# A change to a kernel

A Trainium2 kernel in raw Bass. Each change is traced through the code before it is run; then its result is given, and at the end why.

## The inputs

From the reference program:

~~~python
kernel_name = 'mk_cond_resid_d4_seqx_r4_45e015'
~~~

The reference program's inputs, by name, type and shape:

~~~text
x: float32 [2, 1024, 256]
cond_1024: float32 [2, 256]
L0_cond_W_q: float32 [256, 256]
L0_cond_b_q: float32 [256]
L0_cond_W_kv: float32 [256, 512]
L0_cond_b_kv: float32 [512]
L0_cond_no_op_k: float32 [1, 16, 1, 16]
L0_cond_no_op_v: float32 [1, 16, 1, 16]
L0_cond_W_proj: float32 [256, 256]
L0_cond_b_proj: float32 [256]
L1_cond_router_w: float32 [8, 256]
L1_cond_router_t_w: float32 [8, 256]
L1_cond_router_bias: float32 [8]
L1_cond_sw1: float32 [512, 256]
L1_cond_sw3: float32 [512, 256]
L1_cond_sw2: float32 [256, 512]
L1_cond_rw1: float32 [8, 128, 256]
L1_cond_rw2: float32 [8, 256, 128]
L2_cond_weight_matrix: float32 [512, 256]
L2_cond_W_proj: float32 [256, 256]
L2_cond_b_proj: float32 [256]
L3_cond_Wx: float32 [256, 1024]
L3_cond_Wh: float32 [256, 1024]
L3_cond_b: float32 [1024]
~~~

## The kernel

This version passes the check below. Parts that the changes do not touch are left out, as marked.

~~~python
from contextlib import ExitStack
import concourse.bass as bass
from concourse import mybir
F32 = mybir.dt.float32
ALU = mybir.AluOpType
ACT = mybir.ActivationFunctionType
AX = mybir.AxisListType
P = 128
B, T, D = 2, 1024, 256
C = D // P
HEADS = 16
HS = 512
MS = HS // P
E = 8
G4 = 4 * D
TOP_K = 2
EPS = 1e-9
CT = 256
CHUNKS = T // CT
NT = B * CT
Q = NT // P
# ... lines 22 to 34 stand in the diff
    for name, width in (("cond", C * B), ("b_q", C), ("b_kv", 2 * C), ("no_k", C), ("no_v", C),
                        ("b_proj", C), ("b_proj2", C), ("router", C * E), ("router_t", C * E),
                        ("router_bias", E), ("head", C * HEADS), ("before", E * E), ("ident", 16)):
        SMALL[name] = (at, at + width)
# ... lines 39 to 46 stand in the diff
            return ctx.enter_context(nc.sbuf_tensor(name, shape, F32))
        def sem(name):
            return ctx.enter_context(nc.semaphore(name))
        xz_dram = nc.dram_tensor("xz_scratch", (B, T, G4), F32).ap()
        comb_dram = nc.dram_tensor("comb_scratch", (CHUNKS, NT * E), F32).ap()
        small_sb = sb("small_sb", [P, N_SMALL])
# ... lines 53 to 63 stand in the diff
        wx_sb = sb("wx_sb", [P, C, G4])
        wh_sb = sb("wh_sb", [P, C, G4])
# ... lines 66 to 78 left out
        before = part("before", "p (e f) -> p e f", e=E)
        ident = part("ident")
        stream = sb("stream", [P, C, B, T])
# ... lines 82 to 94 left out
        x1 = sb("x1", [P, C, NT])
        x2 = sb("x2", [P, C, NT])
        x3 = sb("x3", [P, C, NT])
# ... lines 98 to 102 left out
        s_top = sb("s_top", [P, Q, E])
        top = sb("top", [P, Q, E])
        den = sb("den", [P, Q])
        den_eps = sb("den_eps", [P, Q])
        den_inv = sb("den_inv", [P, Q])
        den_ok = sb("den_ok", [P, Q])
        inv_ok = sb("inv_ok", [P, Q])
        half_bad = sb("half_bad", [P, Q])
        comb_a = sb("comb_a", [P, Q, E])
        comb_b = sb("comb_b", [P, Q, E])
        comb = sb("comb", [P, Q, E])
# ... lines 114 to 123 stand in the diff
        bank = [ctx.enter_context(nc.psum_tensor(f"bank{n}", [P, 512], F32)) for n in range(8)]
        t_if_b = bank[3][:, 0:3 * HC].rearrange("p (g c r) -> p g c r", g=3, r=32)
        t_c_b = bank[4][:, 0:HC].rearrange("p (c r) -> p c r", r=32)
        cell_b = bank[5][:, 0:4 * C * B].rearrange("p (v q k) -> p v q k", v=2, k=2)
        g_pairs = bank[6][:, 0:4 * C * B].rearrange("p (v q k) -> p v q k", v=2, k=2)
# ... lines 129 to 136 stand in the diff
        heads_made = sem("heads_made")
        u_made = sem("u_made")
# ... lines 139 to 141 left out
        rep_made = sem("rep_made")
        d_made = sem("d_made")
# ... lines 144 to 149 stand in the diff
        comb_out = sem("comb_out")
        comb_stored = sem("comb_stored")
        comb_in = sem("comb_in")
        up_made = sem("up_made")
        sig_out = sem("sig_out")
        gated_out = sem("gated_out")
        shared_out = sem("shared_out")
        hid_made = sem("hid_made")
        gelu_out = sem("gelu_out")
        expert_out = sem("expert_out")
        moe_made = sem("moe_made")
        x2_out = sem("x2_out")
        lin_made = sem("lin_made")
        x3_out = sem("x3_out")
        x3_kept = sem("x3_kept")
        xz_made = sem("xz_made")
        xz_out = sem("xz_out")
        xz_stored = [sem(f"xz_stored{q}") for q in range(Q)]
# ... lines 168 to 170 left out
        t_if = sem("t_if")
        t_c = sem("t_c")
        t_o = sem("t_o")
# ... lines 174 to 177 left out
        cell = sem("cell")
        cell_tanh = sem("cell_tanh")
        hid = sem("hid")
        staged_clear = sem("staged_clear")
# ... lines 182 to 252 stand in the diff
            act.dma_start(wu_sb[:], wu).then_inc(w_in["wu"], 16)
            act.dma_start(stream[:, :, :, :], x).then_inc(x_in, 16)
            act.wait_ge(small_in, 16)
            act.wait_ge(u_made, 1)
            for m in range(C):
                nc.scalar.activation(u_act[:, m, :], bank[4][:, m * B:(m + 1) * B], ACT.Gelu,
                                     bias=b_proj2[:, m:m + 1]).then_inc(u_out, 1)
            act.wait_ge(setup_out, 5)
            with act.Fori(0, CHUNKS) as i:
                act.wait_ge(d_made, i + 1)
                for b in range(B):
                    nc.scalar.activation(w1[:, b, :], bank[0][0:HEADS, b * CT:(b + 1) * CT], ACT.Sigmoid,
                                         bias=score_b[:, b:b + 1]).then_inc(w1_out, 1)
# ... lines 266 to 295 stand in the diff
                return ap.unsqueeze(2).to_broadcast([P, C, B])
# ... lines 297 to 300 left out
            nc.vector.tensor_tensor(kv[:, :, :], bank[0][:, 0:2 * C * B].rearrange("p (m b) -> p m b", b=B),
                                    b_kv.unsqueeze(2).to_broadcast([P, 2 * C, B]), ALU.add).then_inc(kv_out, 1)
# ... lines 303 to 307 left out
            for dst, src in ((k_heads, k_diff), (v_heads, v_diff)):
                for m in range(C):
                    nc.vector.tensor_tensor(dst[:, m, :, :],
                                            head[:, m, :].unsqueeze(1).to_broadcast([P, B, HEADS]),
                                            src[:, m, :].unsqueeze(2).to_broadcast([P, B, HEADS]),
                                            ALU.mult).then_inc(heads_made, 1)
# ... lines 314 to 318 left out
            nc.vector.tensor_tensor(attn_b[:, :], bank[2][:, 8:8 + C], b_proj, ALU.add).then_inc(setup_out, 1)
# ... lines 320 to 324 left out
                                  bank[5][:, 0:C * B]).then_inc(setup_out, 1)
# ... lines 326 to 331 stand in the diff
                        out=x1[:, c, :].rearrange("p (b t) -> p b t", b=B),
                        in0=bank[1 + c][:, :].rearrange("p (b t) -> p b t", b=B), scalar=attn_b[:, c:c + 1],
                        in1=stream[:, c, :, bass.ds(i * CT, CT)], op0=ALU.add, op1=ALU.add).then_inc(x1_out, 1)
                steps = 11
                done = [0]
                def step(ins):
                    done[0] += 1
                    ins.then_inc(top_step, 1)
                    dve.wait_ge(top_step, i * steps + done[0])
                rivals = sel[:, :, :].unsqueeze(2).to_broadcast([P, Q, E, E])
                own = sel[:, :, :].unsqueeze(3).to_broadcast([P, Q, E, E])
# ... lines 343 to 350 left out
                step(nc.vector.tensor_reduce(rank[:, :, :], beats[:, :, :, :], AX.X, ALU.add))
                nc.vector.tensor_scalar(top[:, :, :], rank[:, :, :], float(TOP_K), None, ALU.is_lt)
                step(nc.vector.scalar_tensor_tensor(out=s_top[:, :, :], in0=rank[:, :, :], scalar=float(TOP_K),
                                                    in1=s_all[:, :, :], op0=ALU.is_lt, op1=ALU.mult))
                step(nc.vector.tensor_reduce(den[:, :], s_top[:, :, :], AX.X, ALU.add))
                nc.vector.tensor_scalar(den_ok[:, :], den[:, :], EPS, None, ALU.is_gt)
                step(nc.vector.tensor_scalar(den_eps[:, :], den[:, :], EPS, None, ALU.add))
                nc.vector.tensor_scalar(half_bad[:, :], den_ok[:, :], -1.0 / TOP_K, 1.0 / TOP_K, ALU.mult, ALU.add)
                step(nc.vector.reciprocal(den_inv[:, :], den_eps[:, :]))
                nc.vector.tensor_tensor(comb_b[:, :, :], top[:, :, :],
                                        half_bad[:, :].unsqueeze(2).to_broadcast([P, Q, E]), ALU.mult)
# ... lines 362 to 415 stand in the diff
                    dve.wait_ge(z_c, now)
                    nc.vector.transpose(bank[4][:, 0:HC], bank[1][:, 0:HC]).then_inc(t_c, 1)
                    dve.wait_ge(a_if, now)
                    dve.wait_ge(cell, now)
                    nc.vector.tensor_tensor(if_act[:, par, 0, :, 1], if_act[:, par, 1, :, 0],
                                            cell_b[:, 1 - par, :, 1], ALU.mult).then_inc(kept, 1)
                    dve.wait_ge(z_o, now)
                    nc.vector.transpose(bank[3][:, 2 * HC:3 * HC], bank[2][:, 0:HC]).then_inc(t_o, 1)
                    dve.wait_ge(a_c, now)
                    dve.wait_ge(kept, now)
                    nc.vector.tensor_tensor_scan(cell_b[:, par, :, :].rearrange("p q k -> p (q k)"),
                                                 g_pairs[:, par, :, :].rearrange("p q k -> p (q k)"),
                                                 if_act[:, par, 0, :, :].rearrange("p q k -> p (q k)"), 0.0,
                                                 ALU.mult, ALU.add).then_inc(cell, 1)
                    dve.wait_ge(cell_tanh, now)
                    dve.wait_ge(a_o, now)
                    if u == 0:
# ... lines 433 to 438 stand in the diff
            pe.wait_ge(w_in["wproj2"], 16)
            for m in range(C):
                for c in range(C):
                    last = nc.tensor.matmul(bank[4][:, m * B:(m + 1) * B], wproj2_sb[:, c, m * P:(m + 1) * P],
                                            cond[:, c, :], start=(c == 0), stop=(c == C - 1))
            last.then_inc(u_made, 1)
            pe.wait_ge(w_in["wkv"], 16)
            for m in range(2 * C):
                for c in range(C):
                    last = nc.tensor.matmul(bank[0][:, m * B:(m + 1) * B], wkv_sb[:, c, m * P:(m + 1) * P],
                                            cond[:, c, :], start=(c == 0), stop=(c == C - 1))
            last.then_inc(kv_made, 1)
            pe.wait_ge(w_in["wq"], 16)
            pe.wait_ge(heads_made, 2 * C)
            for c in range(C):
                for m in range(C):
                    last = nc.tensor.matmul(bank[1][:, c * B * HEADS:(c + 1) * B * HEADS],
# ... lines 456 to 458 left out
            last.then_inc(setup_made, 1)
# ... lines 460 to 463 left out
            pe.wait_ge(w_in["wproj"], 16)
            for c in range(C):
                for m in range(C):
                    last = nc.tensor.matmul(bank[2][:, 8 + c:9 + c], wproj_sb[:, m, c * P:(c + 1) * P],
                                            no_v[:, m:m + 1], start=(m == 0), stop=(m == C - 1))
            last.then_inc(setup_made, 1)
            for b in range(B):
                for m in range(C):
                    last = nc.tensor.matmul(bank[3][0:HEADS, b * D:(b + 1) * D], v_heads[:, m, b, :],
                                            wproj_sb[:, m, :], start=(m == 0), stop=(m == C - 1))
            last.then_inc(setup_made, 1)
            pe.wait_ge(w_in["wu"], 16)
            pe.wait_ge(u_out, C)
            for c in range(C):
                for m in range(C):
                    last = nc.tensor.matmul(bank[5][:, c * B:(c + 1) * B], wu_sb[:, m, c * P:(c + 1) * P],
                                            u_act[:, m, :], start=(m == 0), stop=(m == C - 1))
            last.then_inc(setup_made, 1)
# ... lines 482 to 484 left out
            with pe.Fori(0, CHUNKS) as i:
                for b in range(B):
                    for c in range(C):
                        last = nc.tensor.matmul(bank[0][0:HEADS, b * CT:(b + 1) * CT], score_w[:, c, b, :],
                                                stream[:, c, b, bass.ds(i * CT, CT)],
                                                start=(c == 0), stop=(c == C - 1))
                last.then_inc(d_made, 1)
                pe.wait_ge(w1_out, i * B + B)
                for c in range(C):
                    for b in range(B):
                        last = nc.tensor.matmul(bank[1 + c][:, b * CT:(b + 1) * CT],
                                                value_w[:, b, c * P:(c + 1) * P], w1[:, b, :],
                                                start=True, stop=True)
                    last.then_inc(attn_made, 1)
                pe.wait_ge(x1_out, i * C + C)
                for q in range(Q):
                    for c in range(C):
                        nc.tensor.matmul(bank[3][:, q * E:(q + 1) * E], x1[:, c, q * P:(q + 1) * P],
                                         router[:, c, :], start=(c == 0), stop=False)
                    for c in range(C):
# ... lines 505 to 571 stand in the diff
                        pe.wait_ge(staged_in[n], both)
                    for z, g0, g1, _, taken in groups:
                        pe.wait_ge(taken, now)
                        for j in range(J):
                            last = nc.tensor.matmul(
                                z[32 * j:32 * j + B, 0:(g1 - g0) * HC].rearrange("p (g m) -> p g m", m=HC),
                                ident[:, k:k + HU + 1:HU], staged_v[:, n, g0:g1, j, :],
# ... lines 579 to 584 stand in the diff
                            for j in range(J):
                                last = nc.tensor.matmul(
                                    z[32 * j:32 * j + B, 0:(g1 - g0) * HC].rearrange("p (g m) -> p g m", m=HC),
# ... lines 588 to 594 stand in the diff
    import concourse.bacc as bacc
    from concourse.bass_utils import run_bass_kernel_spmd
    a = {k: np.asarray(v) for k, v in inputs.items()}
    def fold_rows(w):
        n = w.shape[1]
        return w.reshape(4, 2, 32, n).transpose(0, 2, 1, 3).reshape(P, C, n)
    def fold_cols(w):
        n = w.shape[0]
        return w.reshape(n, 4, 2, 32).transpose(0, 2, 1, 3).reshape(n, D)
    def plain_rows(w):
        return w.reshape(-1, P, w.shape[1]).transpose(1, 0, 2)
# ... lines 606 to 609 left out
    before = (np.arange(E)[None, :] < np.arange(E)[:, None]).astype(f).reshape(1, E * E)
    parts = {
# ... lines 612 to 614 left out
        "no_k": vector(a["L0_cond_no_op_k"].reshape(-1)),
        "no_v": vector(a["L0_cond_no_op_v"].reshape(-1)),
        "b_proj": fold_rows(a["L0_cond_b_proj"].reshape(D, 1)),
        "b_proj2": vector(a["L2_cond_b_proj"]),
        "router": fold_rows(a["L1_cond_router_w"].T),
        "router_t": fold_rows(a["L1_cond_router_t_w"].T),
        "router_bias": np.broadcast_to(a["L1_cond_router_bias"][None, :], (P, E)),
        "head": plain_rows(heads),
# ... lines 623 to 639 stand in the diff
        "wx": fold_rows(a["L3_cond_Wx"]),
        "wh": fold_rows(a["L3_cond_Wh"]),
        "bias_z": np.broadcast_to(a["L3_cond_b"][None, :], (P, G4)),
# ... lines 643 to 645 left out
    for name in _INS:
        v = np.ascontiguousarray(arrays[name])
        feed[f"in_{name}"] = v
        args.append(nc.dram_tensor(f"in_{name}", v.shape, mybir.dt.from_np(v.dtype), kind="ExternalInput").ap())
    args.append(nc.dram_tensor("out_y", (P, C, B, T), F32, kind="ExternalOutput").ap())
# ... lines 651 to 655 left out
~~~

## The check

Each version is built for the chip and then run in the instruction-level simulator with its race detector on. The run must end, and the outputs must be finite and agree with the reference within bounds. A version can fail by a data race, a semaphore race, a deadlock, NaN or inf, wrong values, a read of memory that it has not written, or a refusal by the build. The simulator fills memory that was never written with NaN and refuses most reads of bytes that still belong to an earlier tile.

## Change 1, to the kernel above

~~~diff
--- before.py
+++ after.py
@@ -22,13 +22,24 @@
 HALVES = CT // P
 XZ_COLS = 512
 NXZ = Q * (G4 // XZ_COLS)
+Q_ORDER = tuple(range(0, Q, HALVES)) + tuple(q for q in range(Q) if q % HALVES)
+LIN_BANKS = (4, 7)
 U = 8
 ITERS = T // U
 HU = U // 2
 J = 4
 HC = D // J
 GI, GF, GO, GC = 0, 1, 2, 3
-STORES = 8
+CITERS = CT // U
+STORES = 2
+UPS = 2 * MS + E
+UNITS = MS + E
+OUTS = UNITS // 2
+JOBS = UPS + C * OUTS
+GATE_ITERS = 2
+REST_ITERS = CITERS - JOBS - GATE_ITERS
+DOWN = 2 * UPS
+assert HU == Q and C == 2 and REST_ITERS > 0
 SMALL = {}
 def _pack_small():
     at = 0
@@ -39,8 +50,7 @@
         at += width
     return at
 N_SMALL = _pack_small()
-def cond_stack_kernel(nc, x, small, wkv, wq, wproj, sw1, sw3, sw2, rw1, rw2, wu, we, wproj2, wx, wh,
-                      bias_z, y):
+def cond_stack_kernel(nc, x, small, wkv, wq, wproj, moe, wu, we, wproj2, wx, wh, bias_z, y):
     ctx = ExitStack()
     with ctx:
         def sb(name, shape):
@@ -53,11 +63,7 @@
         wkv_sb = sb("wkv_sb", [P, C, 2 * D])
         wq_sb = sb("wq_sb", [P, C, D])
         wproj_sb = sb("wproj_sb", [P, C, D])
-        sw1_sb = sb("sw1_sb", [P, C, HS])
-        sw3_sb = sb("sw3_sb", [P, C, HS])
-        sw2_sb = sb("sw2_sb", [P, MS, D])
-        rw1_sb = sb("rw1_sb", [P, E, C, P])
-        rw2_sb = sb("rw2_sb", [P, E, D])
+        moe_sb = sb("moe_sb", [P, 2 * JOBS, P])
         wu_sb = sb("wu_sb", [P, C, D])
         we_sb = sb("we_sb", [P, C, D])
         wproj2_sb = sb("wproj2_sb", [P, C, D])
@@ -114,10 +120,11 @@
         comb_all = sb("comb_all", [P, NT, E])
         sig = sb("sig", [P, 2, NT])
         gated = sb("gated", [P, 2, NT])
-        shared = sb("shared", [P, MS, NT])
-        expert = sb("expert", [P, E, NT])
+        gate_in = sb("gate_in", [P, NT])
+        hidden = sb("hidden", [P, UNITS, NT])
         xz_sb = sb("xz_sb", [P, Q, G4])
         staged = sb("staged", [P, 2, 4, D])
+        blocks = sb("blocks", [P, 2, P])
         h_ring = sb("h_ring", [P, U, C, B])
         if_act = sb("if_act", [P, 2, 2, C * B, 2])
         o_act = sb("o_act", [P, 2, C * B])
@@ -129,8 +136,8 @@
         c_tanh = bank[6][:, 4 * C * B:6 * C * B].rearrange("p (v q) -> p v q", v=2)
         small_in = sem("small_in")
         x_in = sem("x_in")
-        w_in = {n: sem(f"{n}_in") for n in ("wkv", "wq", "wproj", "sw1", "sw3", "sw2", "rw1", "rw2", "wu",
-                                            "we", "wproj2", "wx", "wh", "bias_z")}
+        w_in = {n: sem(f"{n}_in") for n in ("wkv", "wq", "wproj", "up", "down", "wu", "we", "wproj2",
+                                            "wx", "wh", "bias_z")}
         kv_made = sem("kv_made")
         kv_out = sem("kv_out")
         diff_made = sem("diff_made")
@@ -144,6 +151,7 @@
         w1_out = sem("w1_out")
         attn_made = sem("attn_made")
         x1_out = sem("x1_out")
+        x1_kept = sem("x1_kept")
         route_made = sem("route_made")
         s_out = sem("s_out")
         top_step = sem("top_step")
@@ -182,71 +190,137 @@
         staged_in = [sem(f"staged_in{n}") for n in range(2)]
         staged_used = [sem(f"staged_used{n}") for n in range(2)]
         added = sem("added")
+        block_in = [sem(f"block_in{n}") for n in range(2)]
+        block_used = [sem(f"block_used{n}") for n in range(2)]
+        job_taken = sem("job_taken")
+        side_sig = sem("side_sig")
+        side_gated = sem("side_gated")
+        side_gelu = sem("side_gelu")
         y_stored = sem("y_stored")
         block = ctx.enter_context(nc.Block())
         @block.sync
         def _(sp):
             sp.dma_start(small_sb[:, :], small).then_inc(small_in, 16)
             for name, dst, src in (("wkv", wkv_sb, wkv), ("wq", wq_sb, wq), ("wproj", wproj_sb, wproj),
-                                   ("sw1", sw1_sb, sw1), ("sw3", sw3_sb, sw3), ("rw1", rw1_sb, rw1),
-                                   ("sw2", sw2_sb, sw2), ("rw2", rw2_sb, rw2), ("we", we_sb, we),
+                                   ("up", moe_sb[:, 0:DOWN, :], moe[:, 0:DOWN, :]),
+                                   ("down", moe_sb[:, DOWN:, :], moe[:, DOWN:, :]), ("we", we_sb, we),
                                    ("wx", wx_sb, wx), ("bias_z", bias_z_sb, bias_z), ("wh", wh_sb, wh)):
                 sp.dma_start(dst[:], src).then_inc(w_in[name], 16)
             with sp.Fori(0, CHUNKS) as i:
                 sp.wait_ge(comb_out, i + 1)
                 sp.dma_start(comb_dram[bass.ds(i, 1), :].rearrange("a (q p e) -> p (a q) e", q=Q, e=E),
                              comb[:, :, :]).then_inc(comb_stored, 16)
-                sp.wait_ge(comb_stored, i * 16 + 16)
+            sp.wait_ge(comb_stored, 16 * (CHUNKS + 1))
+            def spread(m):
                 sp.dma_start(comb_all[:, :, :].rearrange("p n e -> p (n e)"),
-                             comb_dram[bass.ds(i, 1), :].partition_broadcast(P).rearrange("p a n -> p (a n)")
+                             comb_dram[bass.ds(m, 1), :].partition_broadcast(P).rearrange("p a n -> p (a n)")
                              ).then_inc(comb_in, 16)
+            def gate_inputs(m):
+                rows = [sp.snap(m * CT + half * P) for half in range(HALVES)]
+                tiles = [sp.snap(m * NXZ + 2 * (at + 1)) for at in range(Q)]
+                for at, q in enumerate(Q_ORDER):
+                    b, half = q // HALVES, q % HALVES
+                    sp.wait_ge(xz_out, tiles[at])
+                    if half == 0:
+                        for n in range(2):
+                            sp.dma_start(staged[b * HU:(b + 1) * HU, n, :, :].rearrange("p g d -> p (g d)"),
+                                         xz_sb[n * HU:(n + 1) * HU, q, :]).then_inc(staged_in[n], 16)
+                    sp.dma_start(xz_dram[b, bass.ds(rows[half], P), :],
+                                 xz_sb[:, q, :]).then_inc(xz_stored[q], 16)
+            def gate_inputs_stored(m):
+                stored = sp.snap(m * 16 + 32)
                 for q in range(Q):
-                    b, half = q // HALVES, q % HALVES
-                    sp.wait_ge(xz_out, i * NXZ + 2 * (q + 1))
-                    sp.dma_start(xz_dram[b, bass.ds(i * CT + half * P, P), :],
-                                 xz_sb[:, q, :]).then_inc(xz_stored[q], 16)
-            def stage(step, n):
+                    sp.wait_ge(xz_stored[q], stored)
+            def stage(used, n, at):
+                sp.wait_ge(staged_used[n], used)
                 for b in range(B):
                     sp.dma_start(staged[b * HU:(b + 1) * HU, n, :, :].rearrange("p g d -> p (g d)"),
-                                 xz_dram[b, bass.ds(step, HU), :]).then_inc(staged_in[n], 16)
-            for q in range(Q):
-                sp.wait_ge(xz_stored[q], 16 * (CHUNKS + 1))
+                                 xz_dram[b, bass.ds(at, HU), :]).then_inc(staged_in[n], 16)
+            def bring(used, n, block_):
+                sp.wait_ge(block_used[n], used)
+                sp.dma_start(blocks[:, n, :], moe_sb[:, bass.ds(block_, 1), :].rearrange("p a n -> p (a n)")
+                             ).then_inc(block_in[n], 16)
+            def rounds(i, first, length, job=None):
+                with sp.Fori(0, length) as k:
+                    at = [sp.snap(i * CT + k * U + (first * U + U + n * HU)) for n in range(2)]
+                    used = sp.snap(i * CITERS + k + (first + 1))
+                    if job is not None:
+                        jobs = sp.snap(i * JOBS + k + (job + 1))
+                        block_ = [sp.snap(k * 2 + (2 * job + n)) for n in range(2)]
+                    for n in range(2):
+                        stage(used, n, at[n])
+                        if job is not None:
+                            bring(jobs, n, block_[n])
+            per_store = CITERS // STORES
+            def store(i, piece):
+                at, count = sp.snap(i * CT + piece * per_store * U), sp.snap(
+                    i * CITERS + ((piece + 1) * per_store + 1))
+                sp.wait_ge(added, count)
+                sp.dma_start(y[:, :, :, bass.ds(at, per_store * U)],
+                             stream[:, :, :, bass.ds(at, per_store * U)]).then_inc(y_stored, 16)
+            spread(0)
+            sp.wait_ge(w_in["up"], 16)
+            for n in range(2):
+                bring(1, n, n)
             sp.wait_ge(staged_clear, 1)
-            for n in range(2):
-                stage(n * HU, n)
-            per_store = ITERS // STORES
-            def store(at, first):
-                sp.wait_ge(added, first + 1)
-                sp.dma_start(y[:, :, :, bass.ds(at, T // STORES)],
-                             stream[:, :, :, bass.ds(at, T // STORES)]).then_inc(y_stored, 16)
-            with sp.Fori(0, STORES - 1) as o:
-                with sp.Fori(0, per_store) as k:
-                    for n in range(2):
-                        sp.wait_ge(staged_used[n], o * per_store + k + 1)
-                        stage((o * per_store + k + 1) * U + n * HU, n)
-                store(o * (T // STORES), (o + 1) * per_store)
-            with sp.Fori(0, per_store - 1) as k:
+            gate_inputs(0)
+            with sp.Fori(0, CHUNKS - 1) as i:
+                chunk_, scaled = sp.snap(i + 1), sp.snap(i * E + E)
+                gate_inputs_stored(i)
+                sp.wait_ge(w_in["down"], 16)
+                sp.wait_ge(expert_out, scaled)
+                spread(chunk_)
+                assert per_store == UPS
+                rounds(i, 0, UPS, 1)
+                store(i, 0)
+                rounds(i, UPS, GATE_ITERS)
+                rounds(i, UPS + GATE_ITERS, C * OUTS - 1, UPS + 1)
+                jobs = sp.snap(i * JOBS + (JOBS + 1))
                 for n in range(2):
-                    sp.wait_ge(staged_used[n], k + (STORES - 1) * per_store + 1)
-                    stage((k + (STORES - 1) * per_store + 1) * U + n * HU, n)
-            store((STORES - 1) * (T // STORES), ITERS)
-            sp.wait_ge(y_stored, 16 * STORES)
+                    bring(jobs, n, n)
+                rounds(i, CITERS - REST_ITERS - 1, REST_ITERS)
+                store(i, 1)
+                used = sp.snap(i * CITERS + CITERS)
+                for n in range(2):
+                    sp.wait_ge(staged_used[n], used)
+                gate_inputs(i + 1)
+            gate_inputs_stored(CHUNKS - 1)
+            for piece in range(STORES):
+                rounds(CHUNKS - 1, piece * per_store, per_store - piece)
+                store(CHUNKS - 1, piece)
+            sp.wait_ge(y_stored, 16 * STORES * CHUNKS)
         @block.gpsimd
         def _(pool):
             pool.sem_inc(x3_kept, 1)
             for q in range(Q):
                 pool.sem_inc(xz_stored[q], 16)
             pool.sem_inc(added, 1)
+            pool.sem_inc(comb_stored, 16)
+            pool.sem_inc(x1_kept, 1)
+            for n in range(2):
+                pool.sem_inc(block_used[n], 1)
+            pool.sem_inc(job_taken, 1)
             pool.memset(staged[:, :, :, :], 0.0).then_inc(staged_clear, 1)
             with pool.Fori(0, CHUNKS) as i:
-                pool.wait_ge(x3_out, i * (C * B) + C * B)
+                pool.wait_ge(x1_out, i * C + C)
                 pool.tensor_copy(stream[:, :, :, bass.ds(i * CT, CT)],
+                                 x1[:, :, :].rearrange("p c (b t) -> p c b t", b=B)).then_inc(x1_kept, 1)
+            def keep(m):
+                pool.wait_ge(x3_out, m * (C * B) + C * B)
+                pool.tensor_copy(stream[:, :, :, bass.ds(m * CT, CT)],
                                  x3[:, :, :].rearrange("p c (b t) -> p c b t", b=B)).then_inc(x3_kept, 1)
-            with pool.Fori(0, ITERS) as i:
-                pool.wait_ge(hid, i * U + U + 1)
-                out = stream[:, :, :, bass.ds(i * U, U)].rearrange("p c b t -> p (c b) t")
+            def add(it):
+                pool.wait_ge(hid, it * U + U + 1)
+                out = stream[:, :, :, bass.ds(it * U, U)].rearrange("p c b t -> p (c b) t")
                 pool.tensor_tensor(out, out, h_ring[:, :, :, :].rearrange("p u c b -> p (c b) u"),
                                    ALU.add).then_inc(added, 1)
+            keep(0)
+            with pool.Fori(0, CHUNKS - 1) as i:
+                with pool.Fori(0, CITERS) as k:
+                    add(i * CITERS + k)
+                keep(i + 1)
+            with pool.Fori(0, CITERS) as k:
+                add(k + (CHUNKS - 1) * CITERS)
         @block.scalar
         def _(act):
             act.dma_start(wproj2_sb[:], wproj2).then_inc(w_in["wproj2"], 16)
@@ -266,30 +340,51 @@
                 act.wait_ge(route_made, i + 1)
                 nc.scalar.activation(s_all[:, :, :].rearrange("p q e -> p (q e)"), bank[3][:, 0:Q * E],
                                      ACT.Sigmoid).then_inc(s_out, 1)
-                for m in range(MS):
-                    act.wait_ge(up_made, i * MS + m + 1)
-                    if m >= 2:
-                        act.wait_ge(gated_out, i * MS + m - 1)
-                    nc.scalar.activation(sig[:, m % 2, :], bank[4 + 2 * (m % 2)][:, :],
-                                         ACT.Sigmoid).then_inc(sig_out, 1)
-                for e in range(E):
-                    act.wait_ge(hid_made, i * E + e + 1)
-                    nc.scalar.activation(expert[:, e, :], bank[e % 4][:, :], ACT.Gelu).then_inc(gelu_out, 1)
-            act.preload_act_table_set("sigmoid_and_others")
-            with act.Fori(0, ITERS) as i:
-                count = [act.snap(i * U + u + 1) for u in range(U + 1)]
+            for m in range(MS):
+                act.wait_ge(up_made, m + 1)
+                if m >= 2:
+                    act.wait_ge(gated_out, m - 1)
+                nc.scalar.activation(sig[:, m % 2, :], bank[4 + 2 * (m % 2)][:, :],
+                                     ACT.Sigmoid).then_inc(sig_out, 1)
+            for e in range(E):
+                act.wait_ge(hid_made, e + 1)
+                nc.scalar.activation(hidden[:, MS + e, :], bank[e % 4][:, :], ACT.Gelu).then_inc(gelu_out, 1)
+            def steps(it, side=None):
+                begun = [act.snap(it * U + u + 2) for u in range(U)]
                 for u in range(U):
-                    par = u % 2
-                    act.wait_ge(t_if, count[u + 1])
+                    if side and u in side:
+                        side[u]()
+                    par, now = u % 2, begun[u]
+                    act.wait_ge(t_if, now)
                     nc.scalar.activation(if_act[:, par, :, :, 0], t_if_b[:, 0:2, :, 0:B],
                                          ACT.Sigmoid).then_inc(a_if, 1)
-                    act.wait_ge(t_c, count[u + 1])
+                    act.wait_ge(t_c, now)
                     nc.scalar.activation(g_pairs[:, par, :, 1], t_c_b[:, :, 0:B], ACT.Tanh).then_inc(a_c, 1)
-                    act.wait_ge(t_o, count[u + 1])
+                    act.wait_ge(t_o, now)
                     nc.scalar.activation(o_act[:, par, :], t_if_b[:, 2, :, 0:B], ACT.Sigmoid).then_inc(a_o, 1)
-                    act.wait_ge(cell, count[u + 1])
+                    act.wait_ge(cell, now)
                     nc.scalar.activation(c_tanh[:, par, :], cell_b[:, par, :, 1],
                                          ACT.Tanh).then_inc(cell_tanh, 1)
+            act.preload_act_table_set("sigmoid_and_others")
+            with act.Fori(0, CHUNKS - 1) as i:
+                with act.Fori(0, MS) as m:
+                    def side_sigmoid():
+                        act.wait_ge(job_taken, i * UPS + m * 2 + 2)
+                        nc.scalar.activation(sig[:, 0, :], gate_in[:, :], ACT.Sigmoid).then_inc(side_sig, 1)
+                    steps(i * CITERS + m * 2)
+                    steps(i * CITERS + m * 2 + 1, {0: side_sigmoid})
+                with act.Fori(0, E) as k:
+                    steps(i * CITERS + k + 2 * MS)
+                def side_gelus():
+                    act.wait_ge(job_taken, i * UPS + UPS + 1)
+                    nc.scalar.activation(hidden[:, MS:UNITS, :], hidden[:, MS:UNITS, :],
+                                         ACT.Gelu).then_inc(side_gelu, 1)
+                    act.preload_act_table_set("sigmoid_and_others")
+                steps(i * CITERS + UPS, {0: side_gelus})
+                with act.Fori(0, CITERS - UPS - 1) as k:
+                    steps(i * CITERS + k + (UPS + 1))
+            with act.Fori(0, CITERS) as k:
+                steps(k + (CHUNKS - 1) * CITERS)
         @block.vector
         def _(dve):
             def pairs(ap):
@@ -326,6 +421,7 @@
             dve.wait_ge(setup_out, 5)
             dve.wait_ge(x_in, 16)
             with dve.Fori(0, CHUNKS) as i:
+                dve.wait_ge(x1_kept, i + 1)
                 for c in range(C):
                     dve.wait_ge(attn_made, i * C + c + 1)
                     nc.vector.scalar_tensor_tensor(
@@ -362,54 +458,67 @@
                 step(nc.vector.tensor_tensor(inv_ok[:, :], den_inv[:, :], den_ok[:, :], ALU.mult))
                 step(nc.vector.tensor_tensor(comb_a[:, :, :], s_top[:, :, :],
                                              inv_ok[:, :].unsqueeze(2).to_broadcast([P, Q, E]), ALU.mult))
+                dve.wait_ge(comb_stored, i * 16 + 16)
                 nc.vector.tensor_tensor(comb[:, :, :], comb_a[:, :, :], comb_b[:, :, :],
                                         ALU.add).then_inc(comb_out, 1)
                 assert done[0] == steps
-                for m in range(MS):
-                    pair = 4 + 2 * (m % 2)
-                    dve.wait_ge(sig_out, i * MS + m + 1)
-                    nc.vector.tensor_tensor(gated[:, m % 2, :], sig[:, m % 2, :], bank[pair][:, :],
-                                            ALU.mult).then_inc(gated_out, 1)
-                    dve.wait_ge(gated_out, i * MS + m + 1)
-                    nc.vector.tensor_tensor(shared[:, m, :], gated[:, m % 2, :], bank[pair + 1][:, :],
-                                            ALU.mult).then_inc(shared_out, 1)
-                dve.wait_ge(comb_in, i * 16 + 16)
-                for e in range(E):
-                    dve.wait_ge(gelu_out, i * E + e + 1)
-                    nc.vector.tensor_tensor(expert[:, e, :], expert[:, e, :], comb_all[:, :, e],
-                                            ALU.mult).then_inc(expert_out, 1)
+            for m in range(MS):
+                pair = 4 + 2 * (m % 2)
+                dve.wait_ge(sig_out, m + 1)
+                nc.vector.tensor_tensor(gated[:, m % 2, :], sig[:, m % 2, :], bank[pair][:, :],
+                                        ALU.mult).then_inc(gated_out, 1)
+                dve.wait_ge(gated_out, m + 1)
+                nc.vector.tensor_tensor(hidden[:, m, :], gated[:, m % 2, :], bank[pair + 1][:, :],
+                                        ALU.mult).then_inc(shared_out, 1)
+            def scale(e):
+                nc.vector.tensor_tensor(hidden[:, MS + e, :], hidden[:, MS + e, :], comb_all[:, :, e],
+                                        ALU.mult).then_inc(expert_out, 1)
+            def layer2(m, c, src):
+                nc.vector.scalar_tensor_tensor(out=x2[:, c, :].rearrange("p (b t) -> p b t", b=B),
+                                               in0=src[:, :].rearrange("p (b t) -> p b t", b=B),
+                                               scalar=1.0 / (1 + TOP_K),
+                                               in1=stream[:, c, :, bass.ds(m * CT, CT)], op0=ALU.mult,
+                                               op1=ALU.add).then_inc(x2_out, 1)
+            def finish(m):
+                dve.wait_ge(x3_kept, m + 1)
                 for c in range(C):
-                    dve.wait_ge(moe_made, i * C + c + 1)
-                    nc.vector.scalar_tensor_tensor(out=x2[:, c, :], in0=bank[4 + c][:, :],
-                                                   scalar=1.0 / (1 + TOP_K), in1=x1[:, c, :], op0=ALU.mult,
-                                                   op1=ALU.add).then_inc(x2_out, 1)
-                dve.wait_ge(x3_kept, i + 1)
-                for c in range(C):
-                    dve.wait_ge(lin_made, i * C + c + 1)
+                    dve.wait_ge(lin_made, m * C + c + 1)
                     for b in range(B):
                         cols = slice(b * CT, (b + 1) * CT)
-                        nc.vector.scalar_tensor_tensor(out=x3[:, c, cols], in0=bank[6 + c][:, cols],
+                        nc.vector.scalar_tensor_tensor(out=x3[:, c, cols], in0=bank[LIN_BANKS[c]][:, cols],
                                                        scalar=cond_out[:, c, b:b + 1], in1=x2[:, c, cols],
                                                        op0=ALU.add, op1=ALU.add).then_inc(x3_out, 1)
                 for n in range(NXZ):
-                    q, g = n // 2, n % 2
+                    q, g = Q_ORDER[n // 2], n % 2
                     cols = slice(g * XZ_COLS, (g + 1) * XZ_COLS)
                     if g == 0:
-                        dve.wait_ge(xz_stored[q], i * 16 + 16)
-                    dve.wait_ge(xz_made, i * NXZ + n + 1)
+                        dve.wait_ge(xz_stored[q], m * 16 + 16)
+                    dve.wait_ge(xz_made, m * NXZ + n + 1)
                     nc.vector.tensor_tensor(xz_sb[:, q, cols], bank[n % 4][:, :], bias_z_sb[:, cols],
                                             ALU.add).then_inc(xz_out, 1)
-            dve.wait_ge(xz_out, CHUNKS * NXZ)
+            dve.wait_ge(comb_in, 16)
+            for e in range(E):
+                dve.wait_ge(gelu_out, e + 1)
+                scale(e)
+            dve.wait_ge(x1_kept, CHUNKS + 1)
+            for c in range(C):
+                dve.wait_ge(moe_made, c + 1)
+                layer2(0, c, bank[4 + c])
+            dve.wait_ge(w_in["bias_z"], 16)
+            finish(0)
+            dve.wait_ge(xz_out, NXZ)
             nc.vector.memset(bank[0][:, :], 0.0).then_inc(t_if, 1)
             nc.vector.memset(bank[1][:, :], 0.0).then_inc(t_c, 1)
             nc.vector.memset(bank[2][:, :], 0.0).then_inc(t_o, 1)
             nc.vector.memset(bank[6][:, 0:6 * C * B], 0.0)
             nc.vector.memset(bank[5][:, 0:4 * C * B], 0.0).then_inc(cell, 1)
             nc.vector.tensor_copy(h_ring[:, U - 1, :, :], cond).then_inc(hid, 1)
-            with dve.Fori(0, ITERS) as i:
-                added_count = dve.snap(i + 1)
-                count = [dve.snap(i * U + u + 1) for u in range(U)]
+            def steps(it, side=None):
+                added_count = dve.snap(it + 1)
+                count = [dve.snap(it * U + u + 1) for u in range(U)]
                 for u in range(U):
+                    if side and u in side:
+                        side[u]()
                     par, now = u % 2, count[u]
                     dve.wait_ge(z_if, now)
                     nc.vector.transpose(bank[3][:, 0:2 * HC], bank[0][:, 0:2 * HC]).then_inc(t_if, 1)
@@ -433,6 +542,52 @@
                         dve.wait_ge(added, added_count)
                     nc.vector.tensor_tensor(h_ring[:, u, :, :].rearrange("p c b -> p (c b)"), o_act[:, par, :],
                                             c_tanh[:, par, :], ALU.mult).then_inc(hid, 1)
+            def job_made(i, k):
+                dve.wait_ge(block_used[1], i * JOBS + k + 2)
+            with dve.Fori(0, CHUNKS - 1) as i:
+                with dve.Fori(0, MS) as m:
+                    def take_gate():
+                        job_made(i, m * 2)
+                        nc.vector.tensor_copy(gate_in[:, :], bank[7][:, :]).then_inc(job_taken, 1)
+                    def side_gate():
+                        dve.wait_ge(side_sig, i * MS + m + 1)
+                        nc.vector.tensor_tensor(gated[:, 0, :], sig[:, 0, :], gate_in[:, :],
+                                                ALU.mult).then_inc(side_gated, 1)
+                    def take_shared():
+                        job_made(i, m * 2 + 1)
+                        dve.wait_ge(side_gated, i * MS + m + 1)
+                        nc.vector.tensor_tensor(hidden[:, bass.ds(m, 1), :].rearrange("p a n -> p (a n)"),
+                                                gated[:, 0, :], bank[7][:, :], ALU.mult).then_inc(job_taken, 1)
+                    steps(i * CITERS + m * 2, {U - 1: take_gate})
+                    steps(i * CITERS + m * 2 + 1, {2: side_gate, U - 1: take_shared})
+                with dve.Fori(0, E) as e:
+                    def take_expert():
+                        job_made(i, e + 2 * MS)
+                        nc.vector.tensor_copy(hidden[:, bass.ds(e + MS, 1), :].rearrange("p a n -> p (a n)"),
+                                              bank[7][:, :]).then_inc(job_taken, 1)
+                    steps(i * CITERS + e + 2 * MS, {U - 1: take_expert})
+                def side_scale(e):
+                    def run():
+                        if e == 0:
+                            dve.wait_ge(side_gelu, i + 1)
+                            dve.wait_ge(comb_in, i * 16 + 32)
+                        scale(e)
+                    return run
+                steps(i * CITERS + UPS, {e + 1: side_scale(e) for e in range(U - 1)})
+                steps(i * CITERS + UPS + 1, {e + 1 - U: side_scale(e) for e in range(U - 1, E)})
+                for c in range(C):
+                    def take_out():
+                        job_made(i, UPS + c * OUTS + OUTS - 1)
+                        layer2(i + 1, c, bank[7])
+                    first = UPS + GATE_ITERS + c * OUTS
+                    with dve.Fori(0, OUTS - 1) as k:
+                        steps(i * CITERS + k + first)
+                    steps(i * CITERS + first + OUTS - 1, {U - 1: take_out})
+                with dve.Fori(0, REST_ITERS) as k:
+                    steps(i * CITERS + k + (CITERS - REST_ITERS))
+                finish(i + 1)
+            with dve.Fori(0, CITERS) as k:
+                steps(k + (CHUNKS - 1) * CITERS)
         @block.tensor
         def _(pe):
             pe.wait_ge(small_in, 16)
@@ -505,67 +660,64 @@
                         last = nc.tensor.matmul(bank[3][:, q * E:(q + 1) * E], cond_rep[:, c, q // HALVES, :],
                                                 router_t[:, c, :], start=False, stop=(c == C - 1))
                 last.then_inc(route_made, 1)
-                pe.wait_ge(w_in["sw1"], 16)
-                pe.wait_ge(w_in["sw3"], 16)
-                for m in range(MS):
-                    pair = 4 + 2 * (m % 2)
-                    if m >= 2:
-                        pe.wait_ge(shared_out, i * MS + m - 1)
-                    for w, k in ((sw1_sb, pair), (sw3_sb, pair + 1)):
-                        for c in range(C):
-                            last = nc.tensor.matmul(bank[k][:, :], w[:, c, m * P:(m + 1) * P], x1[:, c, :],
-                                                    start=(c == 0), stop=(c == C - 1))
-                    last.then_inc(up_made, 1)
-                pe.wait_ge(w_in["rw1"], 16)
                 pe.wait_ge(s_out, i + 1)
-                for e in range(E):
-                    if e >= 4:
-                        pe.wait_ge(gelu_out, i * E + e - 3)
+            pe.wait_ge(w_in["up"], 16)
+            pe.wait_ge(x1_kept, CHUNKS + 1)
+            for m in range(MS):
+                pair = 4 + 2 * (m % 2)
+                if m >= 2:
+                    pe.wait_ge(shared_out, m - 1)
+                for w in range(2):
                     for c in range(C):
-                        last = nc.tensor.matmul(bank[e % 4][:, :], rw1_sb[:, e, c, :], x1[:, c, :],
+                        last = nc.tensor.matmul(bank[pair + w][:, :].rearrange("p (b t) -> p b t", b=B),
+                                                moe_sb[:, 2 * (2 * m + w) + c, :], stream[:, c, :, 0:CT],
                                                 start=(c == 0), stop=(c == C - 1))
-                    last.then_inc(hid_made, 1)
-                pe.wait_ge(w_in["sw2"], 16)
-                pe.wait_ge(w_in["rw2"], 16)
-                pe.wait_ge(shared_out, i * MS + MS)
+                last.then_inc(up_made, 1)
+            for e in range(E):
+                if e >= 4:
+                    pe.wait_ge(gelu_out, e - 3)
                 for c in range(C):
-                    cols = slice(c * P, (c + 1) * P)
-                    for m in range(MS):
-                        nc.tensor.matmul(bank[4 + c][:, :], sw2_sb[:, m, cols], shared[:, m, :],
-                                         start=(m == 0), stop=False)
-                    for e in range(E):
-                        if c == 0:
-                            pe.wait_ge(expert_out, i * E + e + 1)
-                        last = nc.tensor.matmul(bank[4 + c][:, :], rw2_sb[:, e, cols], expert[:, e, :],
-                                                start=False, stop=(e == E - 1))
-                    last.then_inc(moe_made, 1)
-                pe.wait_ge(w_in["we"], 16)
-                pe.wait_ge(x2_out, i * C + C)
+                    last = nc.tensor.matmul(bank[e % 4][:, :].rearrange("p (b t) -> p b t", b=B),
+                                            moe_sb[:, 2 * (2 * MS + e) + c, :], stream[:, c, :, 0:CT],
+                                            start=(c == 0), stop=(c == C - 1))
+                last.then_inc(hid_made, 1)
+            pe.wait_ge(w_in["down"], 16)
+            pe.wait_ge(shared_out, MS)
+            for c in range(C):
+                for k in range(UNITS):
+                    if c == 0 and k >= MS:
+                        pe.wait_ge(expert_out, k - MS + 1)
+                    last = nc.tensor.matmul(bank[4 + c][:, :], moe_sb[:, DOWN + c * UNITS + k, :],
+                                            hidden[:, k, :], start=(k == 0), stop=(k == UNITS - 1))
+                last.then_inc(moe_made, 1)
+            def finish(m):
+                pe.wait_ge(x2_out, m * C + C)
                 for c in range(C):
                     for k in range(C):
-                        last = nc.tensor.matmul(bank[6 + c][:, :], we_sb[:, k, c * P:(c + 1) * P], x2[:, k, :],
-                                                start=(k == 0), stop=(k == C - 1))
+                        last = nc.tensor.matmul(bank[LIN_BANKS[c]][:, :], we_sb[:, k, c * P:(c + 1) * P],
+                                                x2[:, k, :], start=(k == 0), stop=(k == C - 1))
                     last.then_inc(lin_made, 1)
-                pe.wait_ge(w_in["wx"], 16)
-                pe.wait_ge(x3_out, i * (C * B) + C * B)
+                pe.wait_ge(x3_out, m * (C * B) + C * B)
                 for n in range(NXZ):
-                    q, g = n // 2, n % 2
+                    q, g = Q_ORDER[n // 2], n % 2
                     if n >= 4:
-                        pe.wait_ge(xz_out, i * NXZ + n - 3)
+                        pe.wait_ge(xz_out, m * NXZ + n - 3)
                     for c in range(C):
                         last = nc.tensor.matmul(bank[n % 4][:, :], x3[:, c, q * P:(q + 1) * P],
                                                 wx_sb[:, c, g * XZ_COLS:(g + 1) * XZ_COLS],
                                                 start=(c == 0), stop=(c == C - 1))
                     last.then_inc(xz_made, 1)
-                pe.wait_ge(xz_out, i * NXZ + NXZ)
+            pe.wait_ge(w_in["we"], 16)
+            pe.wait_ge(w_in["wx"], 16)
+            finish(0)
             wh_v = wh_sb[:, :, :].rearrange("p c (g j m) -> p c g j m", g=4, j=J)
             staged_v = staged[:, :, :, :].rearrange("p n g (j m) -> p n g j m", j=J)
             groups = ((bank[0], GI, GF + 1, z_if, t_if), (bank[1], GC, GC + 1, z_c, t_c),
                       (bank[2], GO, GO + 1, z_o, t_o))
             pe.wait_ge(w_in["wh"], 16)
-            with pe.Fori(0, ITERS) as i:
-                count = [pe.snap(i * U + u + 1) for u in range(U)]
-                both = pe.snap(i * (16 * B) + 16 * B)
+            def steps(it, side=None):
+                count = [pe.snap(it * U + u + 1) for u in range(U)]
+                both = pe.snap(it * (16 * B) + 16 * B)
                 for u in range(U):
                     now, prev, n, k = count[u], (u - 1) % U, u // HU, u % HU
                     if k == 0:
@@ -579,6 +731,8 @@
                                 start=True, stop=False, skip_group_check=True)
                     if k == HU - 1:
                         last.then_inc(staged_used[n], 1)
+                    if side:
+                        side(u)
                     pe.wait_ge(hid, now)
                     for z, g0, g1, made, _ in groups:
                         for c in range(C):
@@ -588,7 +742,48 @@
                                     h_ring[:, prev, c, :], wh_v[:, c, g0:g1, j, :],
                                     start=False, stop=(c == C - 1), skip_group_check=True)
                         last.then_inc(made, 1)
-_INS = ("x", "small", "wkv", "wq", "wproj", "sw1", "sw3", "sw2", "rw1", "rw2", "wu", "we", "wproj2", "wx",
+            def job(count, u, rhs, start=False, stop=False, free=None):
+                n, tile = u // Q, u % Q
+                if tile == 0:
+                    pe.wait_ge(block_in[n], count * 16 + 16)
+                if u == 0 and free:
+                    free()
+                last = nc.tensor.matmul(bank[7][:, tile * P:(tile + 1) * P], blocks[:, n, :], rhs(n, tile),
+                                        start=start and n == 0, stop=stop and n == 1, skip_group_check=True)
+                if tile == Q - 1:
+                    last.then_inc(block_used[n], 1)
+            with pe.Fori(0, CHUNKS - 1) as i:
+                with pe.Fori(0, UPS) as k:
+                    def tokens(n, tile):
+                        return stream[:, n, tile // HALVES,
+                                      bass.ds(i * CT + (CT + tile % HALVES * P), P)]
+                    def taken():
+                        pe.wait_ge(job_taken, i * UPS + k + 1)
+                    steps(i * CITERS + k, lambda u: job(i * JOBS + k, u, tokens, True, True, taken))
+                with pe.Fori(0, GATE_ITERS) as k:
+                    steps(i * CITERS + k + UPS)
+                with pe.Fori(0, C) as c:
+                    def out(r, start, stop, free=None):
+                        def units(n, tile):
+                            return hidden[:, bass.ds(r * 2 + n, 1), tile * P:(tile + 1) * P
+                                          ].rearrange("p a n -> p (a n)")
+                        steps(i * CITERS + c * OUTS + r + (UPS + GATE_ITERS),
+                              lambda u: job(i * JOBS + c * OUTS + r + UPS, u, units, start, stop, free))
+                    def ready():
+                        pe.wait_ge(expert_out, i * E + 2 * E)
+                        pe.wait_ge(x2_out, i * C + c + C)
+                    out(0, True, False, ready)
+                    with pe.Fori(1, OUTS - 1) as r:
+                        out(r, False, False)
+                    out(OUTS - 1, False, True)
+                with pe.Fori(0, REST_ITERS) as k:
+                    steps(i * CITERS + k + (CITERS - REST_ITERS))
+                pe.wait_ge(hid, i * CT + CT + 1)
+                finish(i + 1)
+                pe.wait_ge(xz_out, i * NXZ + 2 * NXZ)
+            with pe.Fori(0, CITERS) as k:
+                steps(k + (CHUNKS - 1) * CITERS)
+_INS = ("x", "small", "wkv", "wq", "wproj", "moe", "wu", "we", "wproj2", "wx",
         "wh", "bias_z")
 def kernel(**inputs):
     import numpy as np
@@ -623,17 +818,23 @@
         "before": np.broadcast_to(before, (P, E * E)),
         "ident": np.eye(P, 16, dtype=f),
     }
+    ups = []
+    for m in range(MS):
+        for name in ("L1_cond_sw1", "L1_cond_sw3"):
+            ups.append(fold_rows(a[name][m * P:(m + 1) * P].T))
+    for e in range(E):
+        ups.append(fold_rows(a["L1_cond_rw1"].reshape(E, P, D)[e].T))
+    down = [plain_rows(fold_cols(a["L1_cond_sw2"].T))]
+    down += [fold_cols(w.T)[:, None, :] for w in a["L1_cond_rw2"]]
+    down = np.concatenate(down, axis=1)
+    downs = [down[:, :, c * P:(c + 1) * P] for c in range(C)]
     arrays = {
         "x": a["x"].reshape(B, T, 4, 2, 32).transpose(2, 4, 3, 0, 1).reshape(P, C, B, T),
         "small": np.concatenate([parts[n].reshape(P, -1) for n in SMALL], axis=1),
         "wkv": fold_rows(a["L0_cond_W_kv"]),
         "wq": plain_rows(fold_cols(a["L0_cond_W_q"].T)),
         "wproj": plain_rows(fold_cols(a["L0_cond_W_proj"])),
-        "sw1": fold_rows(a["L1_cond_sw1"].T),
-        "sw3": fold_rows(a["L1_cond_sw3"].T),
-        "sw2": plain_rows(fold_cols(a["L1_cond_sw2"].T)),
-        "rw1": a["L1_cond_rw1"].reshape(E, P, 4, 2, 32).transpose(2, 4, 0, 3, 1).reshape(P, E, C, P),
-        "rw2": np.stack([fold_cols(w.T) for w in a["L1_cond_rw2"]], axis=1),
+        "moe": np.concatenate(ups + downs, axis=1),
         "wu": plain_rows(fold_cols(a["L2_cond_weight_matrix"][:D])),
         "we": fold_rows(fold_cols(a["L2_cond_weight_matrix"][D:])),
         "wproj2": fold_rows(a["L2_cond_W_proj"]),
~~~

### Trace

1. Hunks in order.
- Constants: Q_ORDER=(0,2,1,3), CITERS=32, UPS=16, UNITS=12, OUTS=6, JOBS=28, REST_ITERS=2, DOWN=32, LIN_BANKS=(4,7).
- Buffers: five MoE weights become moe_sb [P,56,P]; shared and expert become hidden [P,12,512]; gate_in and blocks are new.
- Semaphores: x1_kept, block_in, block_used, job_taken, side_sig, side_gated and side_gelu are new.
- SP: comb store loop, spread, gate_inputs, rounds, bring, store.
- Pool: x1 goes to stream, then keep and add per chunk.
- ACT and DVE: the MoE of chunk 0 stays up front; for chunks 1 to 3 side work sits inside the recurrence steps.
- PE: job() puts side matmuls into bank[7]; finish(m) per chunk.
- Host: arrays ups and downs.

2. Space and packing. The removed weights take 4096*3+8192*2 = 28672 bytes, and moe_sb takes 56*128*4 = 28672. hidden equals shared plus expert (24576). Growth is gate_in 2048 plus blocks 1024. Printed large buffers sum to about 170 KB, so no space concern shows. ups gives 16 arrays of [P,2,P], blocks 0..31; downs gives 12 blocks for c=0 from 32 and 12 for c=1 from 44. PE uses `DOWN + c * UNITS + k`. The indices agree.

3. Does the staging count fit? `rounds` stages iteration first+k+1 after staged_used reaches i*32+first+k+1. The calls give 1..16, 17..18, 19..29 and 30..31, and gate_inputs supplies iteration 0 straight from xz_sb partitions 0..3 and 4..7. staged_in gains 32 per iteration and PE waits it*32+32. The last chunk uses lengths 16 and 15, which is 31. The counts close.

4. Are the blocks brought for the right job? block_used starts at 1. Job 0 gets blocks 0 and 1; rounds(i,0,16,1) brings jobs 1..16 with blocks 2..33 after counts k+2; rounds(i,18,11,17) brings jobs 17..27. `bring(jobs, n, n)` waits i*28+29. PE waits block_in at count*16+16, one DMA in flight per slot. Down job 16+6c+r needs blocks 32+12c+2r+n, which is 2*job+n.

5. Deadlock in the side work? At iteration it, u=7, DVE runs take_* first and waits block_used[1] >= i*28+k+2. PE issues the u=7 tile before `pe.wait_ge(hid, now)`, and that tile needs only a block brought earlier. The store at iteration 16 waits added >= i*32+17; iteration 16 is already staged. side_gelus waits job_taken i*16+17, reached at the end of iteration 15. PE `ready` at iteration 18 waits expert_out i*8+16, met by the scales in iterations 16 and 17. No cycle is found.

6. Bank reuse. finish(i+1) writes banks 4 and 7, then 0..3. PE first waits hid i*256+257 and x2_out, so DVE and ACT are done with bank 4 and bank 7 has been read. Cell state in banks 5 and 6 is untouched. `pe.wait_ge(xz_out, i * NXZ + 2 * NXZ)` guards banks 0..3 before the next steps. The leftover values in unused rows are finite, and only r in 0:B is read after the transpose.

7. DRAM and comb. comb_stored starts at 16; DVE waits i*16+16 before rewriting comb; SP waits 80 before spread(0). The next spread waits expert_out i*8+8, so comb_all is free. Closed.

8. Pool: keep(0) writes stream columns, and add(0) reads and writes them. Does anything order them? x3_kept is not waited by Pool, and added_count=1 at it=0 comes from the earlier sem_inc. Only Pool's own order stands between them. The Trainium skill warns of Pool instructions reading partitions of a different core; here the partitions are the same, and each core starts N+1 after its share of N. The hazard is not real on that account, though a strict detector could object. It stays a weaker suspicion.

9. Accumulation in bank[7]. job() has `n, tile = u // Q, u % Q`, writes `bank[7][:, tile * P:(tile + 1) * P]`, and sets `start=start and n == 0`. An up job has start=True. Running u by hand:
- u=0: tile 0, columns 0..127, start, n=0.
- u=1: tile 1, columns 128..255, start.
- u=2: tile 2, start.
- u=3: tile 3, columns 384..511, start.
- u=4: tile 0, n=1, no start; u=5, 6, 7: tiles 1, 2, 3 likewise.
All outputs cover 128 partitions, hence all four quadrants of one 2 KiB bank. The Trainium skill's PSUM page says a first matmul with the flag clears the written bits over the whole bank in the quadrants it touches, not merely over its columns. After u=3 only the bits of columns 384..511 are set.

10. At u=4 the bits of columns 0..127 are clear, so the second half of the contraction overwrites the first instead of adding. The same holds at u=5 and u=6. Only tile 3 adds. Does a line prevent it? `skip_group_check=True` merely lets the interleaving through. The z groups elsewhere also use start=True several times in a bank, but at partitions 32*j, separate quadrants, so they are safe. Between u=3 and u=4 no other matmul touches bank 7.

11. Extent. For chunks 1, 2 and 3 every gate, up and expert product lacks its c=0 contraction half for 384 of 512 columns. In the down jobs, out(0) has start=True, so the r=0, n=0 unit is lost for tiles 0..2; later r have no start and add properly. The old bits are set for tile 3 only, and u=4..6 set the rest, so the middle rounds r=1..4 are sound. x2, x3, xz and the recurrence of chunks 1 to 3 inherit the error. Values stay finite: overwritten products are ordinary numbers. Chunk 0 is right, since there c runs inside each whole-bank group.

12. Weighing. The lost partial sums are certain on every schedule and raise no error. The Pool order of step 8 is only a possible complaint. Counts, blocks and bank handovers hold. The forecast is a run that ends with finite outputs that miss the reference from token 256 on.

Verdict before the run: it gives wrong values (chance of passing: 12 in 100).

### Result

The version failed with a data race.

~~~text
RaceCondition: Single-core race (core 0)
READ(stream) without proper synchronization with prior op WRITE(stream) which is Pool instruction #10, but this READ is only synchronized with Pool instructions through #9.
Prior Instruction I-542 :  PL TensorCopy wait:S[x3_out]>=4 out=[dt.float32@stream_set:[[4096, 128], [1024, 4], [1, 256]]] in=[dt.float32@x3_set:[[1024, 128], [1, 1024]]]  update:S[x3_kept]++1
Current Instruction I-562 :  PL TensorTensor out=[dt.float32@stream_set:R[Pool_tmp_565][[4096, 128], [1024, 4], [1, 8]]] in=[dt.float32@stream_set:R[Pool_tmp_565][[4096, 128], [1024, 4], [1, 8]], dt.float32@h_ring_set:[[32, 128], [1, 4], [4, 8]]] op=AluOpType.add  update:S[added]++1
~~~

## Trying a fix

Step 8 named the pair: I-542 is the keep(m) copy, released by x3_out>=4 (so keep(0)), and I-562 the add's stream read, synchronized through Pool #9, not #10. keep must wait for its own x3_kept count, m + 2. Steps 9 and 10's bank[7] flag slip is mended too.

~~~diff
--- before.py
+++ after.py
@@ -310,4 +310,5 @@
                 pool.tensor_copy(stream[:, :, :, bass.ds(m * CT, CT)],
                                  x3[:, :, :].rearrange("p c (b t) -> p c b t", b=B)).then_inc(x3_kept, 1)
+                pool.wait_ge(x3_kept, m + 2)
             def add(it):
                 pool.wait_ge(hid, it * U + U + 1)
@@ -750,5 +751,5 @@
                     free()
                 last = nc.tensor.matmul(bank[7][:, tile * P:(tile + 1) * P], blocks[:, n, :], rhs(n, tile),
-                                        start=start and n == 0, stop=stop and n == 1, skip_group_check=True)
+                                        start=start and u == 0, stop=stop and n == 1, skip_group_check=True)
                 if tile == Q - 1:
                     last.then_inc(block_used[n], 1)
~~~

x3_kept starts at 1, so keep(m) brings it to m + 2 and the next add finds the copy complete. With the start flag only at u=0, bank[7] is cleared once; tiles 1 to 3 overwrite on clear bits and every second half adds. No wait closes a cycle and no buffer grows. The risks are the simulator's clearing extent differing from the whole bank, and another race behind this one. Chance of passing: 68 in 100.

The patched version passed the check.

The run confirms that the patched version passes; it was not run on a chip. The wait at the end of `keep` cures the race: each chunk's first `add` now starts after the finished copy. It gives up nothing that the change set out to do. The flag hunk follows the PSUM rule of step 9, but no run tested it alone, so this pass does not show by itself that the old flags gave wrong values.

## Why change 1 failed

The check does not take issue order on Pool as ordering a read after a write; its message shows this. No wait before the first `add` covers the copy of `keep(0)`. In the old kernel chunk 3's copy was the uncovered one, and DVE's waits on `added` ordered it through earlier adds before any `add` reached chunk 3.

Harm on a chip is unclear: both operands start at the same partition, so each core rereads its own share, while the Trainium skill's warning concerns a different core.

The trace in hindsight. Step 8 found the exact pair and wrote "Only Pool's own order stands between them", then dismissed it as "not real on that account". It took a warning about different cores for an ordering on the same core, though the check fails on any race. Counting `x3_kept` would have shown it: initial 1, then 2 from `keep(0)`, with DVE's wait at 1 and none at 2 before the first `add`. Step 12 then ranked the pair as "only a possible complaint", although it stands in iteration 0, before any side-job result reaches the recurrence.

Steps 9 to 11 describe a separate fault that recounts correctly by the PSUM page. The run stopped at the race, so the wrong values they forecast were never observed. The patched version lacks that fault: `start=start and u == 0` clears the bank once, ahead of its four column groups, and tiles 1 to 3 overwrite on clear bits.

To carry over. When a copy and the add that consumes it are moved next to each other on Pool, count the copy's own completion semaphore and find a wait before the add that reaches the value after that copy, or one that covers the completion of a later Pool compute instruction, as the old kernel's waits on `added` did. An initial increment can make an existing wait fall one short.
